# A change to a kernel

A Trainium2 kernel in raw Bass. Each change is traced through the code before it is run; then its result is given, and at the end why.

## The inputs

From the reference program:

~~~python
kernel_name = 'mk_macaron_d2_jaxref_r4_e5dcd2'
~~~

The reference program's inputs, by name, type and shape:

~~~text
L0_attn_x: float32 [4, 1024, 256]
L0_attn_Wq: float32 [256, 256]
L0_attn_Wk: float32 [256, 256]
L0_attn_Wv: float32 [256, 256]
L0_ffn_w_gate: float32 [16, 256]
L0_ffn_w1_e: float32 [16, 128, 256]
L0_ffn_w3_e: float32 [16, 128, 256]
L0_ffn_w2_e: float32 [16, 256, 128]
L0_ffn_w1_s: float32 [256, 256]
L0_ffn_w3_s: float32 [256, 256]
L0_ffn_w2_s: float32 [256, 256]
L1_attn_Wq: float32 [256, 256]
L1_attn_Wk: float32 [256, 256]
L1_attn_Wv: float32 [256, 256]
L1_attn_Wo: float32 [256, 256]
L1_attn_rel: float32 [16, 129]
L1_attn_ln_gamma: float32 [256]
L1_attn_ln_beta: float32 [256]
L1_ffn_weight: float32 [256, 256]
L1_ffn_bias: float32 [256]
~~~

## The kernel

This version passes the check below. Parts that the changes do not touch are left out, as marked.

~~~python
import numpy as np
import concourse.bass as bass
from concourse import mybir
from contextlib import ExitStack
F32 = mybir.dt.float32
F32R = mybir.dt.float32r
BF16 = mybir.dt.bfloat16
U32 = mybir.dt.uint32
ALU = mybir.AluOpType
ACT = mybir.ActivationFunctionType
AXIS = mybir.AxisListType
P = 128
BATCH, SEQ, D = 4, 1024, 256
KD = D // P
BT = SEQ // P
NT = BATCH * BT
CT = 4
CH = CT * P
NCH = NT // CT
E, F = 16, 128
NG, EG = 4, 4
TOP_G, TOP_E = 2, 4
NX = E + 2
HEADS, DH, REL = 16, 16, 128
HG = 4
NHG = HEADS // HG
MQ = 32
BLK, FP6_MAX = 32, 7.5
LN_EPS = 1e-5
BANK = 512
MASKED = -1e30
LOWEST = -3e38
SLOTS = [(0, 0), (0, 1), (1, 0), (0, 2), (2, 0), (1, 1)]
KS_ROWS = DH * len(SLOTS)
MROWS = 3
ROUND_EVEN = 1.5 * 2.0 ** 20
ROUND_ODD = ROUND_EVEN + 0.125
class Sem:
    def __init__(self, handle):
        self.handle, self.value = handle, 0
    def on(self, instruction, by=1):
        self.value += by
        instruction.then_inc(self.handle, by)
        return self, self.value
    def dma(self, instruction):
        return self.on(instruction, 16)
class Waiter:
    def __init__(self, engine):
        self.engine, self.seen = engine, {}
    def wait(self, *marks):
        for sem, value in marks:
            if self.seen.get(sem, 0) < value:
                self.engine.wait_ge(sem.handle, value)
                self.seen[sem] = value
class Bank:
    def __init__(self, ap):
        self.ap, self.free = ap, []
def macaron(nc, x_d, wg_d, w1_d, w3_d, w2_d, aq_d, ak_d, av_d, fw_d, fb_d, lq_d, lk_d, lv_d, lo_d,
# ... lines 59 to 61 left out
    def sb(stack, name, shape, dt=F32):
        uid[0] += 1
        return stack.enter_context(nc.sbuf_tensor(f"{name}_{uid[0]}", shape, dt))
    sems = {}
    def S(name):
        if name not in sems:
            sems[name] = Sem(ctx.enter_context(nc.semaphore(name)))
        return sems[name]
    pe_i, act_i, dve_i, pool_i, sp_i = nc.tensor, nc.scalar, nc.vector, nc.gpsimd, nc.sync
    PE, ACTE, DVE, POOL, SP = (Waiter(e) for e in (pe_i, act_i, dve_i, pool_i, sp_i))
    with ctx:
        psum = ctx.enter_context(nc.psum_tensor("psum", [P, 8, BANK], F32))
        def fence():
            s = S("fence")
            for e in (pe_i, act_i, dve_i, pool_i, sp_i):
                mark = s.on(e.drain())
            for w in (PE, ACTE, DVE, POOL, SP):
                w.wait(mark)
        X = sb(ctx, "x", [P, NT, D])
        ident = sb(ctx, "ident", [P, P])
# ... lines 82 to 84 left out
        z = S("const").on(pool_i.memset(ident[:, :], 0.0))
        POOL.wait(z)
        z = S("const").on(pool_i.affine_select(out=ident[:, :], in_=ident[:, :], compare_op=ALU.not_equal,
                                               fill=1.0, base=0, pattern=[[-1, P]], channel_multiplier=1))
        POOL.wait(z)
        ident_ok = S("const").on(pool_i.tensor_copy(identb[:, :], ident[:, :]))
        PE.wait(ident_ok)
        def split(stack, name, shape):
            return sb(stack, name + "_hi", shape, F32R), sb(stack, name + "_lo", shape, F32R)
        def split_weight(stage, hi, lo, loaded):
            ACTE.wait(loaded)
            m = S("w_hi").on(act_i.activation(hi, stage, ACT.Copy))
            POOL.wait(m, loaded)
            return S("w_lo").on(pool_i.tensor_tensor(lo, stage, hi.bitcast(F32), ALU.subtract))
        def three(out, a, b, first, last, ai, bi):
            (ah, al), (bh, bl) = a, b
            pe_i.matmul(out, ai(ah), bi(bh), start=first, stop=False)
            pe_i.matmul(out, ai(ah), bi(bl), start=False, stop=False)
            return pe_i.matmul(out, ai(al), bi(bh), start=False, stop=last)
        class Norm:
            def __init__(self, stack, n):
                self.n = n
                self.stats = sb(stack, "stats", [P, n, 6])
                self.mv = sb(stack, "mean_var", [P, n, 2])
                self.ve = sb(stack, "var_eps", [P, n])
                self.sd = sb(stack, "std", [P, n])
                self.r = sb(stack, "rstd", [P, n])
                self.t = sb(stack, "newton", [P, n])
                self.r2 = sb(stack, "rstd2", [P, n])
            def go(self, src, dst, after=()):
                ln = S("ln")
                def dv(ins):
                    m = ln.on(ins)
                    DVE.wait(m)
                    return m
                DVE.wait(*after)
                for t in range(self.n):
                    m = ln.on(dve_i.bn_stats(self.stats[:, t, :], src[:, t, :]))
                DVE.wait(m)
                for t in range(self.n):
                    m = ln.on(dve_i.bn_aggr(self.mv[:, t, :], self.stats[:, t, :]))
                DVE.wait(m)
                m = ln.on(dve_i.tensor_scalar(self.ve[:, :], self.mv[:, :, 1], LN_EPS, None, ALU.add))
                ACTE.wait(m)
                root = S("sqrt").on(act_i.activation(self.sd[:, :], self.ve[:, :], ACT.Sqrt))
                yield
                DVE.wait(root, m)
                dv(dve_i.reciprocal(self.r[:, :], self.sd[:, :]))
                dv(dve_i.tensor_tensor(self.t[:, :], self.r[:, :], self.r[:, :], ALU.mult))
                dv(dve_i.tensor_tensor(self.t[:, :], self.t[:, :], self.ve[:, :], ALU.mult))
                dv(dve_i.tensor_scalar(self.t[:, :], self.t[:, :], -0.5, 1.5, ALU.mult, ALU.add))
                dv(dve_i.tensor_tensor(self.r2[:, :], self.r[:, :], self.t[:, :], ALU.mult))
                yield
                for t in range(self.n):
                    m = ln.on(dve_i.tensor_scalar(dst[:, t, :], src[:, t, :], self.mv[:, t, 0:1],
                                                  self.r2[:, t:t + 1], ALU.subtract, ALU.mult))
                self.done = m
                yield
        def turn(src, dst, bank_of, ready, free):
            PE.wait(ready)
            for k in range(KD):
                bank = bank_of()
                PE.wait(*bank.free)
                for t in range(CT):
                    ins = pe_i.transpose(bank.ap[:, t * P:(t + 1) * P], src[:, t, k * P:(k + 1) * P], ident[:, :])
                m = S("turned").on(ins)
                ACTE.wait(m, *free)
                hi = S("xt_hi").on(act_i.activation(dst[0][:, k, :], bank.ap, ACT.Copy))
                DVE.wait(hi)
                m = S("xt_lo").on(dve_i.tensor_tensor(dst[1][:, k, :], bank.ap, dst[0][:, k, :].bitcast(F32),
                                                      ALU.subtract))
                bank.free = [hi, m]
                yield
            turn.done = m
            turn.read = S("turned"), S("turned").value
        def run(gen):
            for _ in gen:
                pass
        def moe(name, ready):
            with ExitStack() as st:
                banks = [Bank(psum[:, i, :]) for i in range(6)]
                outs = [Bank(psum[:, i, :]) for i in range(6, 8)]
                at = [0]
                def next_bank():
                    at[0] += 1
                    return banks[(at[0] - 1) % 6]
# ... lines 171 to 176 left out
                xn = sb(st, "xn", [P, CT, D])
# ... lines 178 to 207 left out
                k_st = [0]
                def load(src, dst, key):
                    i = k_st[0] % n_st
                    k_st[0] += 1
# ... lines 212 to 222 left out
                for half in wg:
                    z = S("zero_pool").on(pool_i.memset(half[:, :, :].bitcast(F32), 0.0))
                ACTE.wait(z)
                POOL.wait(z)
                def load_pair(e):
                    cols = slice(e * F, (e + 2) * F)
                    load(w1_d[:, :, cols], [w[:, :, cols] for w in w1], ("1", e // 2))
                    load(w3_d[:, :, cols], [w[:, :, cols] for w in w3], ("3", e // 2))
                    load(w2_d[:, e:e + 2, :], [w[:, e:e + 2, :] for w in w2], ("2", e // 2))
                load(wg_d, [w[:, :, 0:E] for w in wg], "g")
                z = S("zero_dve").on(dve_i.memset(pick[:, :, :], 0.0))
                POOL.wait(z)
                for part in range(3):
                    z = S("zero_pool").on(pool_i.affine_select(
                        out=pick[:, :, :], in_=pick[:, :, :], compare_op=ALU.not_equal, fill=1.0,
                        base=-part * E, pattern=[[-1, E], [0, P]], channel_multiplier=1))
                    POOL.wait(z)
                z = S("zero_dve").on(dve_i.memset(lower[:, :, :], 1.0))
                z2 = S("zero_dve").on(dve_i.memset(glower[:, :, :], 1.0))
                POOL.wait(z, z2)
                z = S("zero_pool").on(pool_i.affine_select(
                    out=lower[:, :, :], in_=lower[:, :, :], compare_op=ALU.is_gt, fill=0.0,
# ... lines 245 to 253 left out
                def dv(ins):
                    m = S("route").on(ins)
                    DVE.wait(m)
                    return m
                def ranks(out, val, low, n, ge_, gt_):
                    mine = val.unsqueeze(3).to_broadcast([P, CT, n, n])
                    other = val.unsqueeze(2).to_broadcast([P, CT, n, n])
                    dve_i.tensor_tensor(ge_, other, mine, ALU.is_ge).then_inc(S("route").handle, 1)
                    S("route").value += 1
                    dv(dve_i.tensor_tensor(gt_, other, mine, ALU.is_gt))
                    dv(dve_i.tensor_tensor(ge_, ge_, low.unsqueeze(1).to_broadcast([P, CT, n, n]), ALU.mult))
                    dv(dve_i.tensor_tensor(ge_, ge_, gt_, ALU.max))
                    return dv(dve_i.tensor_reduce(out, ge_, AXIS.X, ALU.add))
                def prepare(c):
# ... lines 268 to 279 left out
                    m = S("logit").on(ins)
                    ACTE.wait(m)
                    m = S("sigm").on(act_i.activation(score_t[:, :], bank.ap[0:E, :], ACT.Sigmoid))
                    bank.free = [m]
# ... lines 284 to 337 left out
                    m = S("logit").on(ins)
                    ACTE.wait(m, *ct_read[i])
                    m = S("ct").on(act_i.activation(ct[i][:, :], half, ACT.Copy))
                    bank.free = [m]
                    ct_ok[i] = m
                    yield
                ORDER = list(range(E, NX)) + list(range(E))
                sg_free, h_free, hs_free = [[], []], [[], []], [[], []]
                pending = {}
                def up(n):
# ... lines 348 to 362 left out
                    if w:
                        PE.wait(ct_ok[i], const_ok, *w.free)
                        wm = S("wide").on(pe_i.matmul(w.ap, pick[:, e, :], ct[i][:, :], start=True, stop=True))
                        ct_read[i][:] = [wm]
                    ACTE.wait(gm, *sg_free[j])
                    m = S("silu").on(act_i.activation(sg[j][:, :], g.ap, ACT.Silu))
                    g.free = [m]
# ... lines 370 to 373 left out
                    if w:
                        DVE.wait(m, wm)
                        m = S("su").on(dve_i.tensor_tensor(h[j][:, :], w.ap, h[j][:, :], ALU.mult))
                        w.free = [m]
                    ACTE.wait(m, *hs_free[j])
                    hi = S("h_hi").on(act_i.activation(hs[j][0][:, :], h[j][:, :], ACT.Copy))
                    POOL.wait(hi, *hs_free[j])
                    lo = S("h_lo").on(pool_i.tensor_tensor(hs[j][1][:, :], h[j][:, :],
                                                           hs[j][0][:, :].bitcast(F32), ALU.subtract))
                    h_free[j] = [lo]
                    pending[n] = (c, e, j, hi, lo)
                def down(n):
                    c, e, j, hi, lo = pending.pop(n)
                    first, last = e == ORDER[0], e == ORDER[-1]
                    PE.wait(hi, w_ready["2", e // 2])
                    if first:
                        PE.wait(*outs[0].free, *outs[1].free)
                    for a, part in ((w2[0], 0), (w2[1], 0), (w2[0], 1)):
                        if part:
                            PE.wait(lo)
                        for k in range(KD):
                            ins = pe_i.matmul(outs[k].ap, a[:, e, k * P:(k + 1) * P], hs[j][part][:, :],
# ... lines 396 to 398 left out
                    if last:
                        ACTE.wait(m, *ot_free)
                        for k in range(KD):
                            m = S("ot").on(act_i.activation(ot[:, k, :], outs[k].ap, ACT.Copy))
# ... lines 403 to 449 left out
                return [[finished[(b + 1) * BT // CT - 1]] for b in range(BATCH)]
        def attention_wide(ready):
            with ExitStack() as st:
                stage = sb(st, "stage", [P, KD, D])
# ... lines 454 to 461 left out
                xn = sb(st, "xn", [P, CT, D])
# ... lines 463 to 480 left out
                def next_single():
                    at[0] += 1
                    return singles[(at[0] - 1) % 8]
                for b in range(BATCH):
                    for s_ in singles:
                        s_.free = [m for q in pairs for m in q.free] + [m for o in outs for m in o.free]
                    for c in range(SEQ // CH):
# ... lines 488 to 491 left out
                        xn_free = [turn.read]
                        PE.wait(turn.done)
                        for w, dst, scale in ((wq, qt, D ** -0.5), (wk, kt, 1.0)):
                            for o in range(KD):
# ... lines 496 to 500 left out
                                m = S("proj").on(ins)
                                ACTE.wait(m, *proj_free)
                                hi = S("p_hi").on(act_i.activation(dst[0][:, o, ch], bank.ap, ACT.Copy, scale=scale))
                                DVE.wait(hi)
                                m = S("p_lo").on(dve_i.scalar_tensor_tensor(
                                    out=dst[1][:, o, ch], in0=bank.ap, scalar=scale,
                                    in1=dst[0][:, o, ch].bitcast(F32), op0=ALU.mult, op1=ALU.subtract))
                                bank.free = [m]
                        for t2 in range(CT // 2):
# ... lines 510 to 516 left out
                            m = S("proj").on(ins)
                            ACTE.wait(m, *proj_free)
                            dst = [a[:, c * CT + 2 * t2:c * CT + 2 * t2 + 2, :].rearrange("p t d -> p (t d)")
                                   for a in v]
                            hi = S("p_hi").on(act_i.activation(dst[0], bank.ap, ACT.Copy))
                            DVE.wait(hi)
                            m = S("p_lo").on(dve_i.tensor_tensor(dst[1], bank.ap, dst[0].bitcast(F32), ALU.subtract))
                            bank.free = [m]
# ... lines 525 to 529 left out
                    def scores(i):
# ... lines 531 to 539 left out
                        m = S("rowmax").on(dve_i.tensor_reduce(mx[:, i:i + 1], pair.ap, AXIS.X, ALU.max, negate=True))
                        ACTE.wait(m, *p_free[i % 2])
                        m = S("exp").on(act_i.activation(p[i % 2][:, :], pair.ap, ACT.Exp, bias=mx[:, i:i + 1],
                                                         scale=1.0, accum_out=den[:, i:i + 1]))
                        pair.free = [m]
                        exp_ok[i] = m
                    def turn_p(i):
# ... lines 547 to 552 left out
                        flat = [a[:, :, :].rearrange("p t d -> p (t d)") for a in pt[i % 2]]
                        ACTE.wait(m, *pt_free[i % 2])
                        hi = S("pt_hi").on(act_i.activation(flat[0], t_pair.ap, ACT.Copy))
                        DVE.wait(hi)
                        m = S("pt_lo").on(dve_i.tensor_tensor(flat[1], t_pair.ap, flat[0].bitcast(F32), ALU.subtract))
                        t_pair.free = [m]
# ... lines 559 to 562 left out
                    def values(i):
                        out = outs[i % 2]
                        PE.wait(pt_ok[i], *out.free)
                        for k in range(BT):
                            ins = three(out.ap, pt[i % 2], v, k == 0, k == BT - 1,
                                        lambda a: a[:, k, :], lambda a: a[:, k, :])
                        m = S("pv").on(ins)
                        pt_free[i % 2] = [m]
                        DVE.wait(m)
                        dst = X[:, b * BT + i, :]
                        m = S("att_x").on(dve_i.scalar_tensor_tensor(
                            out=dst, in0=out.ap, scalar=rden[:, i:i + 1], in1=dst, op0=ALU.mult, op1=ALU.add))
                        out.free = [m]
                        return m
                    scores(0)
                    for i in range(BT):
                        if i + 1 < BT:
                            scores(i + 1)
                        turn_p(i)
                        if i:
                            values(i - 1)
                    last = values(BT - 1)
                    proj_free = [(S("pv"), S("pv").value)]
                fence()
                return [[last]] * BATCH
        class Quantize:
            def __init__(self, stack, n):
                self.n = n
                nb = n * D // BLK
                self.amax, self.scale, self.inv = (sb(stack, s, [P, nb]) for s in ("amax", "scale", "inv"))
                self.v, self.e, self.a, self.b = (sb(stack, s, [P, nb, BLK]) for s in ("v", "e", "ra", "rb"))
                self.dst_free = []
            def go(self, src, dst, after):
                s = S("quant")
                nb = self.n * D // BLK
                blocks = src.rearrange("p (b k) -> p b k", k=BLK)
                def dv(ins):
                    m = s.on(ins)
                    DVE.wait(m)
                    return m
                DVE.wait(*after)
                dv(dve_i.tensor_reduce(self.amax[:, :], blocks, AXIS.X, ALU.max, apply_absolute_value=True))
                dv(dve_i.tensor_scalar(self.scale[:, :], self.amax[:, :], 1.0 / FP6_MAX, 1e-30, ALU.mult, ALU.max))
                dv(dve_i.reciprocal(self.inv[:, :], self.scale[:, :]))
                wide = lambda a: a[:, :].unsqueeze(2).to_broadcast([P, nb, BLK])
                dv(dve_i.tensor_tensor(self.v[:, :, :], blocks, wide(self.inv), ALU.mult))
                dv(dve_i.tensor_scalar(self.e[:, :, :].bitcast(U32), self.v[:, :, :].bitcast(U32), 0x7F800000, None,
                                       ALU.bitwise_and))
                dv(dve_i.tensor_scalar(self.e[:, :, :], self.e[:, :, :], 1.0, None, ALU.max))
                for out, c in ((self.a, ROUND_EVEN), (self.b, ROUND_ODD)):
                    dv(dve_i.scalar_tensor_tensor(out=out[:, :, :], in0=self.e[:, :, :], scalar=c,
                                                  in1=self.v[:, :, :], op0=ALU.mult, op1=ALU.add))
                    dv(dve_i.scalar_tensor_tensor(out=out[:, :, :], in0=self.e[:, :, :], scalar=-c,
                                                  in1=out[:, :, :], op0=ALU.mult, op1=ALU.add))
                dv(dve_i.tensor_tensor(self.a[:, :, :], self.a[:, :, :], self.b[:, :, :], ALU.min))
                DVE.wait(*self.dst_free)
                return dv(dve_i.tensor_tensor(dst.rearrange("p (b k) -> p b k", k=BLK), self.a[:, :, :],
                                              wide(self.scale), ALU.mult))
        def fp6_linear(ready):
            with ExitStack() as st:
                banks = [Bank(psum[:, i, :]) for i in range(8)]
                at = [0]
                def next_bank():
                    at[0] += 1
                    return banks[(at[0] - 1) % 8]
                wraw = sb(st, "wraw", [P, KD, D])
                wd = sb(st, "wd", [P, KD, D])
                wt = split(st, "wt", [P, KD, D])
                hbias = sb(st, "hbias", [P, D])
                quant_w, quant = Quantize(st, KD), Quantize(st, CT)
                norm = Norm(st, CT)
                xn = sb(st, "xn", [P, CT, D])
                xd = [sb(st, f"xd{i}", [P, CT, D]) for i in range(2)]
                xt = [split(st, f"xt{i}", [P, KD, CH]) for i in range(2)]
                m = S("w_in0").dma(sp_i.dma_start(wraw[:, :, :], fw_d.rearrange("(k p) i -> p k i", p=P)))
                mb = S("w_in1").dma(sp_i.dma_start(hbias[:, :], fb_d.unsqueeze(0).to_broadcast([P, D])))
                POOL.wait(mb)
                hb_ok = S("hb").on(pool_i.tensor_scalar(hbias[:, :], hbias[:, :], 0.5, None, ALU.mult))
                POOL.wait(hb_ok)
                flat = lambda a: a[:, :, :].rearrange("p t d -> p (t d)")
                m = quant_w.go(flat(wraw), flat(wd), [m])
                PE.wait(m)
                for k in range(KD):
                    bank = next_bank()
                    for o in range(KD):
                        ins = pe_i.transpose(bank.ap[:, o * P:(o + 1) * P], wd[:, o, k * P:(k + 1) * P], ident[:, :])
                    m = S("turned").on(ins)
                    ACTE.wait(m)
                    hi = S("xt_hi").on(act_i.activation(wt[0][:, k, :], bank.ap[:, 0:D], ACT.Copy))
                    DVE.wait(hi)
                    m = S("xt_lo").on(dve_i.tensor_tensor(wt[1][:, k, :], bank.ap[:, 0:D],
                                                          wt[0][:, k, :].bitcast(F32), ALU.subtract))
                    bank.free = [m]
                PE.wait(m)
                xt_free, xd_free, done = [[], []], [[], []], {}
                for c in range(NCH):
                    i = c % 2
                    xc = X[:, c * CT:(c + 1) * CT, :]
                    run(norm.go(xc, xn, ready[c * CT // BT]))
                    POOL.wait(norm.done)
                    biased = S("biased").on(pool_i.tensor_tensor(
                        xc, xc, hbias[:, :].unsqueeze(1).to_broadcast([P, CT, D]), ALU.add))
                    quant.dst_free = xd_free[i]
                    m = quant.go(flat(xn), flat(xd[i]), [norm.done])
                    run(turn(xd[i], xt[i], next_bank, m, xt_free[i]))
                    xd_free[i] = [turn.read]
                    PE.wait(turn.done)
                    for t2 in range(CT // 2):
                        bank = next_bank()
                        PE.wait(*bank.free)
                        for t in range(2):
                            tt = 2 * t2 + t
                            for k in range(KD):
                                ins = three(bank.ap[:, t * D:(t + 1) * D], xt[i], wt, k == 0, k == KD - 1,
                                            lambda a: a[:, k, tt * P:(tt + 1) * P], lambda a: a[:, k, :])
                        m = S("lin").on(ins)
                        xt_free[i] = [m]
                        DVE.wait(m, biased)
                        dst = X[:, c * CT + 2 * t2:c * CT + 2 * t2 + 2, :].rearrange("p t d -> p (t d)")
                        m = S("lin_x").on(dve_i.scalar_tensor_tensor(
                            out=dst, in0=bank.ap, scalar=0.5, in1=dst, op0=ALU.mult, op1=ALU.add))
                        bank.free = [m]
                    done[c] = m
                fence()
                return [[done[(b + 1) * BT // CT - 1]] for b in range(BATCH)]
        def attention_heads(ready):
            with ExitStack() as st:
                W = SEQ
                RL = P - 1 + P + REL + 1
                RL = 3 * P
                rel_scr = nc.dram_tensor("rel_scr", (HEADS, RL), F32, kind="Internal").ap()
                qk_scr = nc.dram_tensor("qk_scr", (2, 2, 3, D, SEQ), BF16, kind="Internal").ap()
                m_scr = nc.dram_tensor("m_scr", (2, 3, HG * BT, P), BF16, kind="Internal").ap()
                wo = sb(st, "wo", [P, KD, D])
                wq, wk, wv = (split(st, n, [P, KD, D]) for n in ("wq", "wk", "wv"))
                gb = sb(st, "gamma_beta", [P, 2, KD])
                band = sb(st, "band", [P, 3, HEADS, 2 * P], BF16)
                band_q = sb(st, "band_q", [P, HEADS, 2 * P], BF16)
                m = S("wo_in").dma(sp_i.dma_start(wo[:, :, :], lo_d.rearrange("(k p) o -> p k o", p=P)))
                PE.wait(m)
                with nc.allow_non_contiguous_dma("1 KB of gamma and beta"):
                    for i, src in enumerate((gamma_d, beta_d)):
                        m = S("gb_in").dma(sp_i.dma_start(gb[:, i, :], src.rearrange("(k p) -> p k", p=P)))
                ACTE.wait(m)
                with ExitStack() as setup:
                    stage = sb(setup, "stage", [P, KD, D])
                    free = []
                    for src, dst in ((lq_d, wq), (lk_d, wk), (lv_d, wv)):
# ... lines 711 to 733 left out
                    z = S("flip").on(pool_i.memset(flip[:, :], 0.0))
                    POOL.wait(z)
                    z = S("flip").on(pool_i.affine_select(
                        out=flip[:, :], in_=flip[:, :], compare_op=ALU.not_equal, fill=1.0, base=-(P - 1),
# ... lines 738 to 770 left out
                NR = 3
# ... lines 772 to 774 left out
                NPT = 3 * HG
                pt = [sb(st, f"pt{i}", [P, BANK]) for i in range(NPT)]
                xn = sb(st, "xn", [P, CT, D])
# ... lines 778 to 781 left out
                NJ = 2
# ... lines 783 to 796 left out
                def next_st():
                    at["st"] += 1
                    return st_banks[(at["st"] - 1) % 3]
                def next_mx():
                    at["mx"] += 1
                    return mx_banks[(at["mx"] - 1) % 3]
# ... lines 803 to 812 left out
                def project(b):
                    par = b % 2
                    for c in range(SEQ // CH):
# ... lines 816 to 818 left out
                        for _ in norm.go(xc, xn, list(ready[b]) + xn_free):
                            yield
                        POOL.wait(norm.done)
                        added = S("y0").on(pool_i.tensor_tensor(xc, xc, xn[:, :, :], ALU.add))
                        x_added[b] = added
                        for _ in norm.go(xn, xn, [norm.done, added]):
                            yield
                        PE.wait(norm.done)
                        for k in range(KD):
                            bank = next_mx()
# ... lines 829 to 833 left out
                            xn_free[:] = [m]
                            ACTE.wait(m, *xt_free)
                            hi = S("xt_hi").on(act_i.activation(xt[0][:, k, :], bank.ap, ACT.Identity,
                                                                bias=gb[:, 1, k:k + 1], scale=gb[:, 0, k:k + 1]))
                            ACTE.wait(*rest_free)
                            full = S("xt_hi").on(act_i.activation(rest[:, :], bank.ap, ACT.Identity,
                                                                  bias=gb[:, 1, k:k + 1], scale=gb[:, 0, k:k + 1]))
                            bank.free = [full]
                            POOL.wait(full, *xt_free)
                            lo = S("xt_lo").on(pool_i.tensor_tensor(xt[1][:, k, :], rest[:, :],
                                                                    xt[0][:, k, :].bitcast(F32), ALU.subtract))
                            rest_free[:] = [lo]
                            yield
                        PE.wait(lo)
                        for n, (w, scale) in enumerate(((wq, DH ** -0.5), (wk, 1.0))):
                            for o in range(KD):
# ... lines 850 to 854 left out
                                m = S("proj").on(ins)
                                ACTE.wait(m, *parts_free)
                                m = S("part").on(act_i.activation(parts[0][:, o, :], bank.ap, ACT.Copy, scale=scale))
                                DVE.wait(m, *rest_free)
# ... lines 859 to 861 left out
                                bank.free = [m]
                                ACTE.wait(m)
                                m = S("part").on(act_i.activation(parts[1][:, o, :], rest[:, :], ACT.Copy))
                                POOL.wait(m, *parts_free)
                                m = S("part2").on(pool_i.tensor_tensor(parts[2][:, o, :], rest[:, :],
                                                                       parts[1][:, o, :], ALU.subtract))
# ... lines 868 to 875 left out
                        for t2 in range(CT // 2):
# ... lines 877 to 884 left out
                            xt_free[:] = [m]
                            ACTE.wait(m, *v1_free[par])
                            t0 = c * CT + 2 * t2
                            m = S("v1").on(act_i.activation(
# ... lines 889 to 896 left out
                def load(u):
                    b, g = divmod(u, NHG)
                    par, r = b % 2, u % NR
                    SP.wait(scr_ok[b, 0], scr_ok[b, 1], *qs_free[r])
                    for s, pair in enumerate(SLOTS):
                        for n, (dst, part) in enumerate(zip((qs[r], ks[r]), pair)):
                            src = qk_scr[par, n, part, g * HG * DH:(g + 1) * HG * DH, :]
                            m = S(f"stack_in{r}").dma(sp_i.dma_start(
                                dst[s * DH:(s + 1) * DH, :, :], src.rearrange("(h d) s -> d h s", d=DH)))
                    loaded[u] = m
                    scr_free[par] = [m] + [x for x in scr_free[par] if x[0] is not m[0]]
# ... lines 908 to 910 left out
                def maxima(u):
                    r, i2 = u % NR, u % 2
                    g = u % NHG
                    POOL.wait(*m3_free[i2])
                    z = S("m3z").on(pool_i.memset(m3[i2][:, :, :], LOWEST))
                    DVE.wait(z)
# ... lines 917 to 979 left out
                CELLS = [(j, c) for c in range(SEQ // BANK) for j in range(BT) if j * P < (c + 1) * BANK]
                def attend(u):
# ... lines 982 to 985 left out
                    def values(cell, slots, marks):
# ... lines 987 to 998 left out
                        if j == (c + 1) * BANK // P - 1:
                            ACTE.wait(m, *ys_free[c])
                            ys_ok[u, c] = S("ys").on(act_i.activation(ys[:, c * BANK:(c + 1) * BANK],
                                                                      y_banks[c].ap, ACT.Copy))
                            y_banks[c].free = [ys_ok[u, c]]
                        return m
                    for j, c in CELLS:
# ... lines 1006 to 1009 left out
                        for h in range(HG):
# ... lines 1011 to 1021 left out
                            at["pt"] += 1
                            ACTE.wait(m, *pt_free[slot])
                            m = S("pexp").on(act_i.activation(pt[slot][:, 0:n], bank.ap[:, 0:n], ACT.Exp))
                            bank.free = [m]
# ... lines 1026 to 1036 left out
                def conclude(u):
# ... lines 1038 to 1061 left out
                    for t4 in range(BT // CT):
                        for k in range(KD):
# ... lines 1064 to 1068 left out
                            turned = S("yturn").on(ins)
                            ACTE.wait(turned, *yd_free)
                            copied = S("yd").on(act_i.activation(yd[:, k, :], bank.ap, ACT.Copy))
                            bank.free = [copied]
                            yield
                        for t2 in range(CT // 2):
# ... lines 1075 to 1082 left out
                            yd_free[:] = [product]
                            DVE.wait(product)
                            t0 = b * BT + t4 * CT + 2 * t2
                            dst = X[:, t0:t0 + 2, :].rearrange("p t d -> p (t d)")
# ... lines 1087 to 1092 left out
                NU = BATCH * NHG
# ... lines 1094 to 1096 left out
                def all_maxima():
                    for u in range(NU):
                        if u >= NR:
                            load(u)
                        yield from maxima(u)
                        yield u
                stream, emitted = all_maxima(), [-1]
                def advance():
                    x = next(stream, None)
                    if x is not None:
                        emitted[0] = x
# ... lines 1108 to 1133 left out
        ready = [[m] for m in x_in]
        ready = moe("a", ready)
        ready = attention_wide(ready)
        ready = moe("b", ready)
        ready = fp6_linear(ready)
        ready = attention_heads(ready)
        ready = fp6_linear(ready)
        for b in range(BATCH):
            SP.wait(*ready[b])
            m = S("x_out").dma(sp_i.dma_start(out_d[b].rearrange("(t p) d -> p t d", p=P),
                                              X[:, b * BT:(b + 1) * BT, :]))
        SP.wait(m)
def kernel(**inputs):
    import concourse.bacc as bacc
    from concourse.bass_utils import run_bass_kernel_spmd
    a = {k: np.asarray(v) for k, v in inputs.items()}
    def turned(w):
        return np.ascontiguousarray(w.T)
    def up(we, ws):
        w = np.concatenate([we.reshape(E * F, D), ws], 0)
        return np.ascontiguousarray(w.T.reshape(KD, P, NX * F).transpose(1, 0, 2))
# ... lines 1155 to 1169 left out
    ins = [nc.dram_tensor(n + "_dram", v.shape, mybir.dt.from_np(v.dtype), kind="ExternalInput").ap()
           for n, v in arrays.items()]
    out = nc.dram_tensor("out_dram", (BATCH, SEQ, D), F32, kind="ExternalOutput").ap()
# ... lines 1173 to 1176 left out
~~~

## The check

Each version is built for the chip and then run in the instruction-level simulator with its race detector on. The run must end, and the outputs must be finite and agree with the reference within bounds. A version can fail by a data race, a semaphore race, a deadlock, NaN or inf, wrong values, a read of memory that it has not written, or a refusal by the build. The simulator fills memory that was never written with NaN and refuses most reads of bytes that still belong to an earlier tile.

## Change 1, to the kernel above

~~~diff
--- before.py
+++ after.py
@@ -107,16 +107,13 @@
                 self.stats = sb(stack, "stats", [P, n, 6])
                 self.mv = sb(stack, "mean_var", [P, n, 2])
                 self.ve = sb(stack, "var_eps", [P, n])
+                self.minus_mean = sb(stack, "minus_mean", [P, n])
                 self.sd = sb(stack, "std", [P, n])
                 self.r = sb(stack, "rstd", [P, n])
                 self.t = sb(stack, "newton", [P, n])
                 self.r2 = sb(stack, "rstd2", [P, n])
-            def go(self, src, dst, after=()):
+            def moments(self, src, after=()):
                 ln = S("ln")
-                def dv(ins):
-                    m = ln.on(ins)
-                    DVE.wait(m)
-                    return m
                 DVE.wait(*after)
                 for t in range(self.n):
                     m = ln.on(dve_i.bn_stats(self.stats[:, t, :], src[:, t, :]))
@@ -126,18 +123,26 @@
                 DVE.wait(m)
                 m = ln.on(dve_i.tensor_scalar(self.ve[:, :], self.mv[:, :, 1], LN_EPS, None, ALU.add))
                 ACTE.wait(m)
-                root = S("sqrt").on(act_i.activation(self.sd[:, :], self.ve[:, :], ACT.Sqrt))
+                self.root = S("sqrt").on(act_i.activation(self.sd[:, :], self.ve[:, :], ACT.Sqrt))
+                self.centre_ok = ln.on(dve_i.tensor_scalar(self.minus_mean[:, :], self.mv[:, :, 0], -1.0, None,
+                                                           ALU.mult))
                 yield
-                DVE.wait(root, m)
+            def rstd(self):
+                def dv(ins):
+                    DVE.wait(S("ln").on(ins))
+                DVE.wait(self.root, self.centre_ok)
                 dv(dve_i.reciprocal(self.r[:, :], self.sd[:, :]))
                 dv(dve_i.tensor_tensor(self.t[:, :], self.r[:, :], self.r[:, :], ALU.mult))
                 dv(dve_i.tensor_tensor(self.t[:, :], self.t[:, :], self.ve[:, :], ALU.mult))
                 dv(dve_i.tensor_scalar(self.t[:, :], self.t[:, :], -0.5, 1.5, ALU.mult, ALU.add))
                 dv(dve_i.tensor_tensor(self.r2[:, :], self.r[:, :], self.t[:, :], ALU.mult))
                 yield
+            def go(self, src, dst, after=()):
+                yield from self.moments(src, after)
+                yield from self.rstd()
                 for t in range(self.n):
-                    m = ln.on(dve_i.tensor_scalar(dst[:, t, :], src[:, t, :], self.mv[:, t, 0:1],
-                                                  self.r2[:, t:t + 1], ALU.subtract, ALU.mult))
+                    m = S("ln").on(dve_i.tensor_scalar(dst[:, t, :], src[:, t, :], self.mv[:, t, 0:1],
+                                                       self.r2[:, t:t + 1], ALU.subtract, ALU.mult))
                 self.done = m
                 yield
         def turn(src, dst, bank_of, ready, free):
@@ -587,102 +592,171 @@
                 return [[last]] * BATCH
         class Quantize:
             def __init__(self, stack, n):
-                self.n = n
-                nb = n * D // BLK
-                self.amax, self.scale, self.inv = (sb(stack, s, [P, nb]) for s in ("amax", "scale", "inv"))
-                self.v, self.e, self.a, self.b = (sb(stack, s, [P, nb, BLK]) for s in ("v", "e", "ra", "rb"))
-                self.dst_free = []
-            def go(self, src, dst, after):
-                s = S("quant")
-                nb = self.n * D // BLK
+                self.n, self.nb = n, n * D // BLK
+                self.amax, self.scale, self.inv = (sb(stack, s, [P, self.nb]) for s in ("amax", "scale", "inv"))
+                self.v, self.e, self.a, self.b, self.shift, self.out = (sb(stack, s, [P, self.nb, BLK]) for s in (
+                    "scaled", "power", "even", "odd", "shift", "quantized"))
+            def go(self, src, after, factor=None, out_free=()):
                 blocks = src.rearrange("p (b k) -> p b k", k=BLK)
+                v, e, a, b = (x[:, :, :] for x in (self.v, self.e, self.a, self.b))
+                wide = lambda x: x[:, :].unsqueeze(2).to_broadcast([P, self.nb, BLK])
+                rows = lambda x: x[:, :].rearrange("p (n k) -> p n k", n=self.n)
                 def dv(ins):
-                    m = s.on(ins)
+                    m = S("quant").on(ins)
                     DVE.wait(m)
                     return m
                 DVE.wait(*after)
                 dv(dve_i.tensor_reduce(self.amax[:, :], blocks, AXIS.X, ALU.max, apply_absolute_value=True))
+                yield
+                if factor is not None:
+                    factor = factor[:, :].unsqueeze(2).to_broadcast([P, self.n, D // BLK])
+                    dv(dve_i.tensor_tensor(rows(self.amax), rows(self.amax), factor, ALU.mult))
                 dv(dve_i.tensor_scalar(self.scale[:, :], self.amax[:, :], 1.0 / FP6_MAX, 1e-30, ALU.mult, ALU.max))
-                dv(dve_i.reciprocal(self.inv[:, :], self.scale[:, :]))
-                wide = lambda a: a[:, :].unsqueeze(2).to_broadcast([P, nb, BLK])
-                dv(dve_i.tensor_tensor(self.v[:, :, :], blocks, wide(self.inv), ALU.mult))
-                dv(dve_i.tensor_scalar(self.e[:, :, :].bitcast(U32), self.v[:, :, :].bitcast(U32), 0x7F800000, None,
-                                       ALU.bitwise_and))
-                dv(dve_i.tensor_scalar(self.e[:, :, :], self.e[:, :, :], 1.0, None, ALU.max))
-                for out, c in ((self.a, ROUND_EVEN), (self.b, ROUND_ODD)):
-                    dv(dve_i.scalar_tensor_tensor(out=out[:, :, :], in0=self.e[:, :, :], scalar=c,
-                                                  in1=self.v[:, :, :], op0=ALU.mult, op1=ALU.add))
-                    dv(dve_i.scalar_tensor_tensor(out=out[:, :, :], in0=self.e[:, :, :], scalar=-c,
-                                                  in1=out[:, :, :], op0=ALU.mult, op1=ALU.add))
-                dv(dve_i.tensor_tensor(self.a[:, :, :], self.a[:, :, :], self.b[:, :, :], ALU.min))
-                DVE.wait(*self.dst_free)
-                return dv(dve_i.tensor_tensor(dst.rearrange("p (b k) -> p b k", k=BLK), self.a[:, :, :],
-                                              wide(self.scale), ALU.mult))
+                m = dv(dve_i.reciprocal(self.inv[:, :], self.scale[:, :]))
+                if factor is not None:
+                    m = dv(dve_i.tensor_tensor(rows(self.inv), rows(self.inv), factor, ALU.mult))
+                yield
+                scaled = S("quant").on(dve_i.tensor_tensor(v, blocks, wide(self.inv), ALU.mult))
+                yield
+                DVE.wait(scaled)
+                m = S("quant").on(dve_i.tensor_scalar(e.bitcast(U32), v.bitcast(U32), 0x7F800000, None,
+                                                      ALU.bitwise_and))
+                yield
+                DVE.wait(m)
+                power = S("quant").on(dve_i.tensor_scalar(e, e, 1.0, None, ALU.max))
+                yield
+                shift = self.shift[:, :, :]
+                ACTE.wait(power)
+                m = S("shift").on(act_i.activation(shift, e, ACT.Copy, scale=ROUND_ODD))
+                POOL.wait(m, scaled)
+                m = S("odd").on(pool_i.tensor_tensor(b, shift, v, ALU.add))
+                POOL.wait(m)
+                odd = S("odd").on(pool_i.tensor_tensor(b, b, shift, ALU.subtract))
+                DVE.wait(power)
+                m = S("quant").on(dve_i.scalar_tensor_tensor(out=a, in0=e, scalar=ROUND_EVEN, in1=v,
+                                                             op0=ALU.mult, op1=ALU.add))
+                yield
+                DVE.wait(m)
+                m = S("quant").on(dve_i.scalar_tensor_tensor(out=a, in0=e, scalar=-ROUND_EVEN, in1=a,
+                                                             op0=ALU.mult, op1=ALU.add))
+                yield
+                DVE.wait(m, odd)
+                m = S("quant").on(dve_i.tensor_tensor(a, a, b, ALU.min))
+                yield
+                DVE.wait(m, *out_free)
+                self.done = S("quant").on(dve_i.tensor_tensor(self.out[:, :, :], a, wide(self.scale), ALU.mult))
+                yield
+        def overlap(gens, width, apart):
+            waiting, active, rounds = list(gens), [], apart
+            while waiting or active:
+                if waiting and len(active) < width and rounds >= apart:
+                    active.append(waiting.pop(0))
+                    rounds = 0
+                rounds += 1
+                active = [g for g in active if next(g, True) is None]
         def fp6_linear(ready):
             with ExitStack() as st:
+                WIDTH = 3
                 banks = [Bank(psum[:, i, :]) for i in range(8)]
                 at = [0]
                 def next_bank():
                     at[0] += 1
                     return banks[(at[0] - 1) % 8]
                 wraw = sb(st, "wraw", [P, KD, D])
-                wd = sb(st, "wd", [P, KD, D])
                 wt = split(st, "wt", [P, KD, D])
                 hbias = sb(st, "hbias", [P, D])
-                quant_w, quant = Quantize(st, KD), Quantize(st, CT)
-                norm = Norm(st, CT)
-                xn = sb(st, "xn", [P, CT, D])
-                xd = [sb(st, f"xd{i}", [P, CT, D]) for i in range(2)]
-                xt = [split(st, f"xt{i}", [P, KD, CH]) for i in range(2)]
-                m = S("w_in0").dma(sp_i.dma_start(wraw[:, :, :], fw_d.rearrange("(k p) i -> p k i", p=P)))
+                quant_w = Quantize(st, KD)
+                quants = [Quantize(st, CT) for _ in range(WIDTH)]
+                norms = [Norm(st, CT) for _ in range(WIDTH)]
+                xms = [sb(st, f"centred{i}", [P, CT, D]) for i in range(WIDTH)]
+                xts = [split(st, f"xt{i}", [P, KD, CH]) for i in range(WIDTH)]
+                flat = lambda a: a[:, :, :].rearrange("p t d -> p (t d)")
+                w_in = S("w_in0").dma(sp_i.dma_start(wraw[:, :, :], fw_d.rearrange("(k p) i -> p k i", p=P)))
                 mb = S("w_in1").dma(sp_i.dma_start(hbias[:, :], fb_d.unsqueeze(0).to_broadcast([P, D])))
                 POOL.wait(mb)
                 hb_ok = S("hb").on(pool_i.tensor_scalar(hbias[:, :], hbias[:, :], 0.5, None, ALU.mult))
                 POOL.wait(hb_ok)
-                flat = lambda a: a[:, :, :].rearrange("p t d -> p (t d)")
-                m = quant_w.go(flat(wraw), flat(wd), [m])
-                PE.wait(m)
-                for k in range(KD):
-                    bank = next_bank()
-                    for o in range(KD):
-                        ins = pe_i.transpose(bank.ap[:, o * P:(o + 1) * P], wd[:, o, k * P:(k + 1) * P], ident[:, :])
-                    m = S("turned").on(ins)
-                    ACTE.wait(m)
-                    hi = S("xt_hi").on(act_i.activation(wt[0][:, k, :], bank.ap[:, 0:D], ACT.Copy))
-                    DVE.wait(hi)
-                    m = S("xt_lo").on(dve_i.tensor_tensor(wt[1][:, k, :], bank.ap[:, 0:D],
-                                                          wt[0][:, k, :].bitcast(F32), ALU.subtract))
-                    bank.free = [m]
-                PE.wait(m)
-                xt_free, xd_free, done = [[], []], [[], []], {}
-                for c in range(NCH):
-                    i = c % 2
+                wt_ok = []
+                def weights():
+                    yield from quant_w.go(flat(wraw), [w_in])
+                    PE.wait(quant_w.done)
+                    wd = quant_w.out[:, :, :].rearrange("p (o b) k -> p o (b k)", o=KD)
+                    for k in range(KD):
+                        bank = next_bank()
+                        for o in range(KD):
+                            ins = pe_i.transpose(bank.ap[:, o * P:(o + 1) * P], wd[:, o, k * P:(k + 1) * P],
+                                                 ident[:, :])
+                        m = S("turned").on(ins)
+                        ACTE.wait(m)
+                        hi = S("xt_hi").on(act_i.activation(wt[0][:, k, :], bank.ap[:, 0:D], ACT.Copy))
+                        yield
+                        DVE.wait(hi)
+                        m = S("xt_lo").on(dve_i.tensor_tensor(wt[1][:, k, :], bank.ap[:, 0:D],
+                                                              wt[0][:, k, :].bitcast(F32), ALU.subtract))
+                        bank.free = [m]
+                    wt_ok.append(m)
+                done = {}
+                xm_free, out_free, xt_free = ([[] for _ in range(WIDTH)] for _ in range(3))
+                def chunk(c):
+                    i = c % WIDTH
+                    norm, quant, xm, xt = norms[i], quants[i], xms[i], xts[i]
                     xc = X[:, c * CT:(c + 1) * CT, :]
-                    run(norm.go(xc, xn, ready[c * CT // BT]))
-                    POOL.wait(norm.done)
+                    yield from norm.moments(xc, ready[c * CT // BT])
+                    ACTE.wait(norm.centre_ok, *xm_free[i])
+                    for t in range(CT):
+                        xm_ok = S("centred").on(act_i.activation(xm[:, t, :], xc[:, t, :], ACT.Identity,
+                                                                 bias=norm.minus_mean[:, t:t + 1]))
+                    POOL.wait(xm_ok, norm.centre_ok)
                     biased = S("biased").on(pool_i.tensor_tensor(
                         xc, xc, hbias[:, :].unsqueeze(1).to_broadcast([P, CT, D]), ALU.add))
-                    quant.dst_free = xd_free[i]
-                    m = quant.go(flat(xn), flat(xd[i]), [norm.done])
-                    run(turn(xd[i], xt[i], next_bank, m, xt_free[i]))
-                    xd_free[i] = [turn.read]
-                    PE.wait(turn.done)
+                    yield from norm.rstd()
+                    yield from quant.go(flat(xm), [xm_ok], norm.r2, out_free[i])
+                    xm_free[i] = [quant.done]
+                    xd = quant.out[:, :, :].rearrange("p (t b) k -> p t (b k)", t=CT)
+                    PE.wait(quant.done)
+                    turned = []
+                    for k in range(KD):
+                        bank = next_bank()
+                        PE.wait(*bank.free)
+                        for t in range(CT):
+                            ins = pe_i.transpose(bank.ap[:, t * P:(t + 1) * P], xd[:, t, k * P:(k + 1) * P],
+                                                 ident[:, :])
+                        m = S("turned").on(ins)
+                        ACTE.wait(m, *xt_free[i])
+                        hi = S("xt_hi").on(act_i.activation(xt[0][:, k, :], bank.ap, ACT.Copy))
+                        turned.append((bank, hi))
+                    out_free[i] = [m]
+                    yield
+                    for k, (bank, hi) in enumerate(turned):
+                        DVE.wait(hi, *xt_free[i])
+                        lo = S("xt_lo").on(dve_i.tensor_tensor(xt[1][:, k, :], bank.ap, xt[0][:, k, :].bitcast(F32),
+                                                               ALU.subtract))
+                        bank.free = [lo]
+                    yield
+                    PE.wait(lo, *wt_ok)
+                    product = []
                     for t2 in range(CT // 2):
                         bank = next_bank()
                         PE.wait(*bank.free)
                         for t in range(2):
                             tt = 2 * t2 + t
                             for k in range(KD):
-                                ins = three(bank.ap[:, t * D:(t + 1) * D], xt[i], wt, k == 0, k == KD - 1,
+                                ins = three(bank.ap[:, t * D:(t + 1) * D], xt, wt, k == 0, k == KD - 1,
                                             lambda a: a[:, k, tt * P:(tt + 1) * P], lambda a: a[:, k, :])
                         m = S("lin").on(ins)
-                        xt_free[i] = [m]
+                        product.append((bank, m))
+                        bank.free = [m]
+                    xt_free[i] = [m]
+                    yield
+                    for t2, (bank, m) in enumerate(product):
                         DVE.wait(m, biased)
                         dst = X[:, c * CT + 2 * t2:c * CT + 2 * t2 + 2, :].rearrange("p t d -> p (t d)")
                         m = S("lin_x").on(dve_i.scalar_tensor_tensor(
                             out=dst, in0=bank.ap, scalar=0.5, in1=dst, op0=ALU.mult, op1=ALU.add))
                         bank.free = [m]
                     done[c] = m
+                    yield
+                overlap([weights()] + [chunk(c) for c in range(NCH)], WIDTH, 5)
                 fence()
                 return [[done[(b + 1) * BT // CT - 1]] for b in range(BATCH)]
         def attention_heads(ready):
~~~

### Trace

1. Inventory, in diff order.
- `Norm`: adds `minus_mean` [P, n]. `go` splits into `moments` (bn, `ve`, Sqrt, negated mean; sems `ln`, `sqrt`), `rstd`, and the final scaling.
- `Quantize`: drops `dst`/`dst_free`; adds `shift` and `out`, each [P, nb, 32]. `go` becomes a generator with an optional `factor`; the odd rounding moves to ACT and Pool (sems `shift`, `odd`).
- `overlap`: round-robin over generators.
- `fp6_linear`: WIDTH 3 sets of buffers; `weights()` and `chunk(c)` generators; centring on ACT (sem `centred`); 8 PSUM banks; `bank.free` set at new places; `wt_ok`; `overlap(..., 3, 5)`.

2. `Norm` in other callers. `go` still yields three times. `minus_mean` reads `mv` after `DVE.wait(m)` on the last bn_aggr. `rstd` waits `self.root, self.centre_ok`; `centre_ok` is a later `ln` value than the `ve` mark, so it covers `ve` as well. When `mv` is rewritten by a second `go`, DVE has already waited `centre_ok`. Growth is 16 bytes of data per Norm.

3. Space in `fp6_linear`. Per partition: X 32 KiB, wraw 2, wt 4, hbias 1, quant_w 6×2=12, three quants 3×6×4=72, xms 12, xts 3×8=24. That is 159 KiB plus idents and small vectors. About 208 KiB is usable, so there is wide margin.

4. Schedule of `overlap`. Start: `rounds=5`, so `weights` joins in round 0. Chunk 0 joins at round 5, chunk 1 at 10. `weights` has 9 yields in quant, then one per k, so 11 yields; its 12th `next` (round 11) appends `wt_ok` and returns True, which drops it. Chunk 2 joins at 15. A chunk yields: moments 1, rstd 1, quant 9, transposes 1, lo 1, product 1, lin_x 1, so 15 yields and a 16th `next` to end. Chunk 0 occupies rounds 5 to 20. Chunk 3 would be due at 20, when three are active, so it joins at 21, after chunk 0 is dropped. Chunk 1 ends at 25 and chunk 4 joins at 26; the last, chunk 7, follows the same pattern. Does chunk c+3 ever share slot c%3 with a live chunk c? No: chunks have equal lengths, and the oldest ends before the next is admitted.

5. Is `wt_ok` empty at the first product? Chunk 0 reaches its product on its 14th `next`, round 18; `wt_ok` was filled at round 11. Its mark is the k=1 `xt_lo`, issued after DVE waited both `xt_hi` marks, so both halves of `wt` are covered.

6. X traffic. bn_stats reads xc after `DVE.wait(*after)`. ACT centring waits `centre_ok`, which DVE signals after that wait. Pool rewrites xc after `POOL.wait(xm_ok, norm.centre_ok)`: `xm_ok` is the fourth `centred` increment of one engine, and `centre_ok` follows completed bn_stats. `lin_x` waits `m, biased`. Chunks touch disjoint tile ranges of X.

7. `factor` and shapes. nb=32, n=4, so `rows` gives [P,4,8] and r2 broadcasts to [P,4,8]. amax(x-mean)·r2 is the block maximum of the normalised values, as r2 is positive. `inv` times r2 applied to centred x gives the same v apart from last-bit rounding. Could the maximum change bucket? Near 7.5 the step is 0.5, so a one-ulp deviation still rounds to 7.5. Other ties can flip only within about 1e-7; sparse flips of one step are small in a 256-term sum.

8. Odd rounding. ROUND_ODD = 1572864.125; at 2^20 the fp32 ulp is 0.125, so it is exact, and e is a power of two, so `shift` is exact. The Trainium skill's ScalarE page gives one fp32 fused multiply-add for scale and bias, so Copy preserves it. Pool computes shift+v, then b-shift, the former arithmetic split in two. The Pool pair has `POOL.wait(m)` between. All operands are SBUF, legal for Pool.

9. Quant hazards, slot reused from c to c+3. ACT reads `e` and Pool reads `v`, `shift`: the min did `DVE.wait(m, odd)`, and `odd` follows the `shift` mark. So DVE's later writes of v and e are ordered. ACT's next `shift` write waits `power`, issued on DVE after that wait. Pool's next `b` write waits `shift` and `scaled`; DVE passed the old min by `DVE.wait(m, *out_free)`. `a` is read by the final multiply, whose `quant` value is below later ones DVE waits. `out` is overwritten after `out_free[i]`, the last `turned` mark of chunk c.
`quant`, `shift`, `odd` and `centred` each have one incrementing engine; interleaved chunks raise a count in issue order, so no wait value is met by a different engine's increment.

10. `xm` and `xt`. ACT's write of xm waits `xm_free` = quant.done. `minus_mean` is read by ACT, and DVE passes `xm_ok` before its next rewrite. ACT and DVE both wait `xt_free[i]`, the last `lin`. Product matmuls wait `lo` for k=1, which follows the k=0 lo on DVE and both hi.

11. PSUM banks. After the transposes, `bank.free` keeps its old value until the next step of that chunk. Can another generator take the bank in that gap? Two other active generators advance once each, with at most two banks each, four in all. The first of a pair returns after six further allocations beyond the second. The same bound covers `bank.free = [m]` after the product, where the real reader `lin_x` is issued one round later. By actual phases (5 apart) fewer overlap. `weights` takes banks 0 and 1 at rounds 9 and 10, before any chunk uses banks. Chunk 0 then takes 2,3 for transposes and 4,5 for products; chunk 1 takes 6,7 and 0,1, waiting the weights' `xt_lo`; chunk 2 takes 2,3, waiting chunk 0's `lo`, which covers the ACT read through `hi`; and 4,5, waiting `lin_x`. Distinct engines therefore do not meet in a bank.

12. Two groups in one product bank: t=0 completes before the t=1 start on PE, and both cover disjoint columns. The PSUM page of the Trainium skill says a start clears bits, not data, so the t=0 sums stay.

13. Views. `out` viewed "p (t b) k -> p t (b k)" is contiguous 256-wide rows; [P,128] slices transpose into 128 columns. Weights with o=2, b=8 work likewise and fill `bank.ap[:, 0:256]`.

14. Deadlock. Every wait names a mark already issued in the emission order, `wt_ok` included, so no cycle can form. `done[c]` is set for all eight chunks before `fence()`. The second call starts after a fence; `w_in0` then rises by another 16 with its own later wait. Callers with omitted lines (moe, attention_wide, attention_heads) use `go` under unchanged signatures; their hidden lines decide nothing seen here.

15. Weighing. No fault follows from the printed lines. The riskiest access is `lin_x` reading a bank whose `free` names only the matmul; it is closed by the four-allocation bound against eight rotating banks. The remaining doubt is rounding flips in value comparison. The forecast is a pass.

Verdict before the run: it passes the check (chance of passing: 90 in 100).

### Result

The version passed the check.

## Why change 1 passed

A near version was refused by the build:

~~~text
ValueError: I-17135: Engine Pool is invalid for TensorScalarPtr instruction. Must be DVE. A scalar_tensor_tensor runs only on the Vector engine (DVE), and the compiler refuses the program. Use nc.vector.scalar_tensor_tensor
  line 758, in fp6_linear: overlap([weights()] + [chunk(c) for c in range(NCH)], WIDTH, 5)
  line 655, in overlap: active = [g for g in active if next(g, True) is None]
  line 680, in weights: yield from quant_w.go(flat(wraw), [w_in])
  line 629, in go: m = S("odd").on(pool_i.scalar_tensor_tensor(out=b, in0=e, scalar=ROUND_ODD, in1=v,
~~~

From that version to this one:

~~~diff
--- before.py
+++ after.py
@@ -595,6 +595,6 @@
                 self.n, self.nb = n, n * D // BLK
                 self.amax, self.scale, self.inv = (sb(stack, s, [P, self.nb]) for s in ("amax", "scale", "inv"))
-                self.v, self.e, self.a, self.b, self.out = (
-                    sb(stack, s, [P, self.nb, BLK]) for s in ("scaled", "power", "even", "odd", "quantized"))
+                self.v, self.e, self.a, self.b, self.shift, self.out = (sb(stack, s, [P, self.nb, BLK]) for s in (
+                    "scaled", "power", "even", "odd", "shift", "quantized"))
             def go(self, src, after, factor=None, out_free=()):
                 blocks = src.rearrange("p (b k) -> p b k", k=BLK)
@@ -626,10 +626,11 @@
                 power = S("quant").on(dve_i.tensor_scalar(e, e, 1.0, None, ALU.max))
                 yield
-                POOL.wait(power)
-                m = S("odd").on(pool_i.scalar_tensor_tensor(out=b, in0=e, scalar=ROUND_ODD, in1=v,
-                                                            op0=ALU.mult, op1=ALU.add))
+                shift = self.shift[:, :, :]
+                ACTE.wait(power)
+                m = S("shift").on(act_i.activation(shift, e, ACT.Copy, scale=ROUND_ODD))
+                POOL.wait(m, scaled)
+                m = S("odd").on(pool_i.tensor_tensor(b, shift, v, ALU.add))
                 POOL.wait(m)
-                odd = S("odd").on(pool_i.scalar_tensor_tensor(out=b, in0=e, scalar=-ROUND_ODD, in1=b,
-                                                              op0=ALU.mult, op1=ALU.add))
+                odd = S("odd").on(pool_i.tensor_tensor(b, b, shift, ALU.subtract))
                 DVE.wait(power)
                 m = S("quant").on(dve_i.scalar_tensor_tensor(out=a, in0=e, scalar=ROUND_EVEN, in1=v,
~~~

The place most easily broken is the odd rounding in `Quantize.go`, which leaves DVE. The near version issued `pool_i.scalar_tensor_tensor(out=b, in0=e, scalar=ROUND_ODD, in1=v, ...)`. The build refused it: "Engine Pool is invalid for TensorScalarPtr instruction. Must be DVE." That rule comes from the message. Here ACT forms the product with `act_i.activation(shift, e, ACT.Copy, scale=ROUND_ODD)`, and Pool only adds and subtracts with `tensor_tensor`, a form the passing kernel already runs on Pool. Operands in SBUF alone would not have sufficed, since the near version's were too.

The split adds a buffer and a third engine, and its waits cover both. `ACTE.wait(power)` orders the read of `e`. `POOL.wait(m, scaled)` orders `shift` and `v`. `POOL.wait(m)` separates the two Pool writes of `b`. `DVE.wait(m, odd)` precedes the minimum and every later DVE rewrite of `v` or `e` in that slot. ACT's next write of `shift` waits for a later `power`, issued after that wait.

Values hold because `e` is a power of two and `ROUND_ODD` is 1572864.125, a multiple of the 0.125 spacing at 2^20. The product is therefore exact, so rounding still happens only in the add, as before. No run on a chip is shown.

The trace in hindsight. The forecast was right. Step 8 decided the case nearest the near version: exact `shift`, then two Pool `tensor_tensor` operations with a wait between. Its legality reason, "All operands are SBUF, legal for Pool", covers memory only; the refused form also had SBUF operands, so the operation itself needed the check. Steps 9 and 11 close slot reuse and bank rotation, and their counts recompute. Step 7 partly guessed that rounding flips stay small; the pass settles that for the check's inputs. Step 14 mentioned left-out callers without resting on them.

To carry over. When a fused multiply-add moves from DVE to Pool, check that Pool accepts that operation and not merely its memory. If it is split across ACT and Pool, check that the intermediate product is exact and that its buffer is ordered on reuse.
